# A change to a kernel

A Trainium2 kernel in raw Bass. Each change is traced through the code before it is run; then its result is given, and at the end why.

## The inputs

The reference program's inputs, by name, type and shape:

~~~text
L0_attn_a_x: float32 [8, 512, 128]
L0_attn_a_time_mix_k: float32 [1, 1, 128]
L0_attn_a_time_mix_v: float32 [1, 1, 128]
L0_attn_a_time_mix_r: float32 [1, 1, 128]
L0_attn_a_time_decay: float32 [128]
L0_attn_a_time_first: float32 [128]
L0_attn_a_Wk: float32 [128, 128]
L0_attn_a_Wv: float32 [128, 128]
L0_attn_a_Wr: float32 [128, 128]
L0_attn_a_Wo: float32 [128, 128]
L0_attn_b_Wq: float32 [128, 128]
L0_attn_b_Wk: float32 [128, 128]
L0_attn_b_Wv: float32 [128, 128]
L0_ffn_W1: float32 [8, 128, 512]
L0_ffn_b1: float32 [8, 512]
L0_ffn_W2: float32 [8, 512, 128]
L0_ffn_b2: float32 [8, 128]
L0_ffn_Wr: float32 [128, 8]
L0_ffn_br: float32 [8]
L1_attn_a_wqk: float32 [128, 128]
L1_attn_a_bqk: float32 [128]
L1_attn_a_gamma: float32 [2, 128]
L1_attn_a_beta: float32 [2, 128]
L1_attn_a_wv: float32 [128, 128]
L1_attn_a_bv: float32 [128]
L1_attn_a_rel_bias: float32 [32]
L1_attn_b_in_proj_w: float32 [512, 128]
L1_attn_b_conv_w: float32 [256, 1, 4]
L1_attn_b_conv_b: float32 [256]
L1_attn_b_x_proj_w: float32 [40, 256]
L1_attn_b_dt_proj_w: float32 [256, 8]
L1_attn_b_dt_proj_b: float32 [256]
L1_attn_b_A_log: float32 [256, 16]
L1_attn_b_D: float32 [256]
L1_attn_b_out_proj_w: float32 [128, 256]
L1_ffn_gate: float32 [128, 8]
L1_ffn_W1: float32 [8, 128, 256]
L1_ffn_b1: float32 [8, 256]
L1_ffn_W2: float32 [8, 256, 128]
L1_ffn_b2: float32 [8, 128]
~~~

## The kernel

This version passes the check below. Parts that the changes do not touch are left out, as marked.

~~~python
from contextlib import ExitStack
import math
import concourse.bass as bass
from concourse import mybir
F32 = mybir.dt.float32
F32R = mybir.dt.float32r
ALU = mybir.AluOpType
ACT = mybir.ActivationFunctionType
AX_X = mybir.AxisListType.X
P = 128
BATCHES = 8
S = 512
TILES = S // P
# ... lines 14 to 17 left out
def count(b, per, n):
    loop, constant = b
    return loop * (2 * per) + (constant * per + n)
def after(b, n):
    return b[0], b[1] + n
def credit(eng, sem, n):
    eng.nop().then_inc(sem, n)
class Steps:
    def __init__(self, eng, sem, per):
        self.eng, self.sem, self.per, self.n = eng, sem, per, 0
# ... lines 28 to 30 left out
    def mark(self, instruction):
        self.n += 1
        instruction.then_inc(self.sem, 1)
    def need(self):
        self.eng.wait_ge(self.sem, count(self.b, self.per, self.n))
# ... lines 36 to 38 left out
class Beside:
# ... lines 40 to 42 left out
    def until(self, turn):
        while self.turn <= turn:
            self.turn = next(self.steps, BATCHES * S)
def rows(b, tile=0, tiles=TILES):
    loop, constant = b
    return bass.ds(loop * (2 * S) + (constant * S + tile * P), tiles * P)
def by_tile(ap):
    return ap.rearrange("p (t d) -> p t d", t=TILES)
def over_batches(eng, body):
    with eng.Fori(0, BATCHES // 2) as loop:
        for half in range(2):
            body((loop, half))
def rounds(eng, body):
    body((0, 0), None, None)
    body((0, 1), (0, 0), None)
    with eng.Fori(0, (BATCHES - 2) // 2) as loop:
        for half in range(2):
            body((loop, half + 2), (loop, half + 1), (loop, half))
    body(None, (0, BATCHES - 1), (0, BATCHES - 2))
    body(None, None, (0, BATCHES - 1))
# ... lines 63 to 68 stand in the diff
    x = m.x[:, columns]
    for t in range(TILES):
        last = dve.bn_stats(m.bn[:, h, t, :], x[:, t * P:(t + 1) * P])
    steps.done(last)
    even, odd, mv, half = m.bn[:, h, :, 0:3], m.bn[:, h, :, 3:6], m.mean_var[:, h], m.half_stats
    dve.tensor_tensor(half[:, 0, :], even[:, :, 1], odd[:, :, 1], ALU.add)
    dve.tensor_tensor(half[:, 1, :], even[:, :, 1], odd[:, :, 1], ALU.subtract)
    steps.done(dve.tensor_tensor(half[:, 2, :], even[:, :, 2], odd[:, :, 2], ALU.add))
    dve.tensor_scalar(mv[:, :, 0], half[:, 0, :], 0.5, None, ALU.mult)
    dve.scalar_tensor_tensor(half[:, 3, :], half[:, 1, :], 0.25, half[:, 1, :], ALU.mult, ALU.mult)
    steps.done(dve.tensor_scalar(half[:, 4, :], half[:, 2, :], 1.0 / P, EPS, ALU.mult, ALU.add))
    dve.tensor_tensor(mv[:, :, 1], half[:, 3, :], half[:, 4, :], ALU.add).then_inc(s.stats, 1)
def normalise(pool, nc, m, s, b, stage):
    h = b[1] % 2
    mv, rstd = m.mean_var[:, h], m.rstd[:, h]
    pool.wait_ge(s.stats, count(b, 1, 8 * stage + 1))
    pool.tensor_tensor(rstd, mv[:, :, 1], m.minus_half[:, :], ALU.pow).then_inc(s.rstd, 1)
    pool.wait_ge(s.transposed, count(b, 1, 8 * stage + 1))
    wide = [P, TILES, P]
    pool.tensor_tensor(by_tile(m.xn[:, h, :]), by_tile(m.x[:, rows(b)]), mv[:, :, 0:1].to_broadcast(wide),
                       ALU.subtract).then_inc(s.centred, 1)
    pool.wait_ge(s.rstd, count(b, 1, 8 * stage + 1))
    pool.wait_ge(s.centred, count(b, 1, 8 * stage + 1))
    pool.tensor_tensor(by_tile(m.xn[:, h, :]), by_tile(m.xn[:, h, :]), rstd.unsqueeze(2).to_broadcast(wide),
                       ALU.mult).then_inc(s.normed, 1)
def transpose_batch(pe, nc, m, s, b, stage):
    pe.wait_ge(s.normed, count(b, 1, 8 * stage + 3))
    pe.wait_ge(s.xt, count(b, 1, 8 * stage + 1))
    for t in range(TILES):
        last = pe.transpose(m.bank[0][:, t * P:(t + 1) * P], m.xn[:, b[1] % 2, t * P:(t + 1) * P], m.ident[:, :])
# ... lines 99 to 102 left out
def xt_ready(eng, s, b, stage):
    eng.wait_ge(s.xt, count(b, 1, 8 * stage + 2))
def experts_tensor(pe, nc, m, s, f, stage):
    NB, E = f.blocks, 8
    outs = E + 1
    if f.use == 0:
        credit(pe, f.out, 3)
    def second_layer(b, u, e):
        h = b[1]
        pe.wait_ge(f.hidden, count(u, E * NB, (e + 1) * NB + 4))
        pe.wait_ge(f.added, count(u, outs, e + 1))
# ... lines 114 to 119 left out
    def body(b):
        u = after(b, BATCHES * f.use)
# ... lines 122 to 129 left out
        for e in range(E):
            if e == 0:
                pe.wait_ge(f.x_low, count(u, 1, 1))
            pe.wait_ge(f.split, 2 * E * f.use + E + e + 1)
            for j in range(NB):
# ... lines 135 to 139 left out
                pe.matmul(out, f.w_low[:, e, block], f.xh[:, h, :], start=False, stop=True).then_inc(f.first, 1)
# ... lines 141 to 144 left out
        for t in range(TILES):
            last = pe.transpose(m.bank[1][0:E, t * P:(t + 1) * P], m.gates[:, t, :], m.ident[:, :])
        last.then_inc(f.gates_turned, 1)
        pe.wait_ge(f.gates_kept, count(u, 1, 2))
        pe.wait_ge(f.added, count(u, outs, E + 1))
# ... lines 150 to 153 left out
    over_batches(pe, body)
def experts_scalar(act, nc, m, s, f, stage):
    NB, E = f.blocks, 8
    outs = E + 1
    if f.use == 0:
        credit(act, f.hidden, 4)
        credit(act, f.gates_kept, 1)
    def body(b):
        u = after(b, BATCHES * f.use)
        act.wait_ge(s.transposed, count(b, 1, 8 * stage + 3))
        act.activation(f.xh[:, b[1] % 2, :], m.bank[0][:, :], ACT.Copy).then_inc(f.x_high, 1)
        keep_transposed(act, nc, m, s, b, stage)
        act.wait_ge(f.shifted, count(u, 1, 1))
        act.activation(m.r_exp[:, :], m.r_d[:, :], ACT.Exp).then_inc(f.exps, 1)
        for e in range(E):
            act.wait_ge(f.out, count(u, outs, e + 2 if e >= 2 else e + 1))
            for j in range(NB):
                n = e * NB + j
                act.wait_ge(f.first, count(u, E * NB, n + 1))
                act.activation(f.hid[:, e % 2, j, :], m.bank[2 + n % 4][:, :], f.func,
                               bias=f.b1[:, n:n + 1]).then_inc(f.hidden, 1)
        act.wait_ge(f.gates_turned, count(u, 1, 1))
# ... lines 176 to 182 stand in the diff
    if f.use == 0:
        credit(dve, f.added, 2)
    steps = Steps(dve, f.steps, 8 + 3 if f.top == 1 else 21 + 3)
    def wide(column):
        return column.unsqueeze(2).to_broadcast([P, TILES, E])
    order = m.order[:, :].rearrange("p (t e) -> p t e", e=E)
    def first_largest(source, hot, peak, top):
        steps.done(dve.tensor_tensor(hot, source, wide(peak), ALU.is_equal))
        steps.done(dve.tensor_tensor(hot, hot, order, ALU.mult))
        steps.done(dve.reduce_max(top, hot, AX_X))
        steps.done(dve.tensor_tensor(hot, hot, wide(top), ALU.is_equal))
    def body(b):
        u = after(b, BATCHES * f.use)
# ... lines 196 to 234 left out
        for e in range(outs):
            dve.wait_ge(f.out, count(u, outs, e + 4))
            dve.wait_ge(f.added, count(u, outs, e + 2))
# ... lines 238 to 244 left out
            last.then_inc(f.added, 1)
# ... lines 246 to 249 left out
    dve.wait_ge(f.split, 2 * E * f.use + E)
    for e in range(E):
        dve.tensor_tensor(f.w_low[:, e, :], f.w1[:, e, :], f.w_high[:, e, :].bitcast(F32), ALU.subtract).then_inc(f.split, 1)
    over_batches(dve, body)
def rwkv_tensor(pe, nc, m, s, f, stage):
    pe.wait_ge(f.weights_mixed, 6)
    def body(new, now, former):
# ... lines 257 to 266 left out
        if now:
            pe.wait_ge(f.mixed, count(now, 1, 1))
            pe.wait_ge(f.added, count(now, 1, 1))
# ... lines 270 to 273 left out
def rwkv_scalar(act, nc, m, s, f, stage):
    act.wait_ge(f.decayed, 1)
    def body(new, now, former):
        if new:
# ... lines 278 to 281 left out
            for n, func, scale in ((0, ACT.Copy, 1.0), (1, ACT.Copy, 1.0), (2, ACT.Tanh, 0.5)):
                act.wait_ge(f.kvr, count(new, 3, n + 1))
                act.activation(f.kvr_kept[:, h, n, :], m.bank[2 + n][:, :], func, scale=scale).then_inc(f.kept, 1)
        if now:
# ... lines 286 to 288 left out
            act.activation(f.inverse[:, :], f.log[:, :], ACT.Exp, scale=-1.0).then_inc(f.inverses, 1)
# ... lines 290 to 295 left out
def rwkv_vector(dve, nc, m, s, f, stage):
    credit(dve, f.added, 1)
    steps = Steps(dve, f.steps, 3)
    ahead = Steps(dve, f.ahead_steps, 3)
    u = f.first[:, :]
    def body(new, now, former):
# ... lines 302 to 309 left out
        if former:
            dve.wait_ge(f.out, count(former, 1, 1))
            dve.tensor_tensor(m.x[:, rows(former)], m.bank[1][:, :], m.x[:, rows(former)], ALU.add).then_inc(f.added, 1)
# ... lines 313 to 328 left out
        if now:
            dve.wait_ge(f.terms, count(now, 1, 1))
            dve.wait_ge(f.scaled, count(now, 2, 2))
            steps.done(dve.tensor_tensor(f.num[:, :], f.ew[:, 1, :], f.num[:, :], ALU.add))
            steps.done(dve.scalar_tensor_tensor(f.num[:, :], tanh_r, 1.0, f.num[:, :], ALU.add, ALU.mult))
            dve.wait_ge(f.inverses, count(now, 1, 1))
            dve.scalar_tensor_tensor(f.rw[:, :], f.num[:, :], 0.5, f.inverse[:, :], ALU.mult, ALU.mult).then_inc(f.mixed, 1)
        if new:
            if former:
                dve.wait_ge(f.added, count(former, 1, 2))
            ahead.begin(new)
            take_statistics(dve, nc, m, s, after(new, 1), stage, ahead)
# ... lines 341 to 347 stand in the diff
            for n, total in ((0, f.sum_w), (1, f.sum_wv)):
                pool.wait_ge(f.sums, count(now, 2, n + 1))
                pool.tensor_tensor(f.ew[:, n, :], f.e[:, h, 2, :], total[:, h, 0:S], ALU.mult).then_inc(f.scaled, 1)
        if new:
            h = new[1] % 2
            pool.wait_ge(f.maxima, count(new, 1, 1))
            pool.tensor_tensor(f.d[:, h, 0, :], f.largest[:, h, 0:S], f.largest[:, h, 1:S + 1], ALU.subtract).then_inc(f.less_pool, 1)
            pool.wait_ge(f.tops, count(new, 1, 1))
            pool.tensor_tensor(f.d[:, h, 2, :], f.largest[:, h, 0:S], f.top[:, :], ALU.subtract).then_inc(f.less_pool, 1)
    rounds(pool, body)
NHEADS, HD = 16, 8
HALF_HEADS = NHEADS // 2
PAIRS = [(i, j) for i in range(3) for j in range(3)]
ONES = len(PAIRS) * HD
SLOTS = 16
RING = 3 + SLOTS * TILES
TAKE_QK = 4
STACKS = 16 * (2 * len(PAIRS) + 1)
def ring(b, n):
    return count(b, RING, 2 + n), 2 + (b[1] + n) % 2
def score_place(slot, tile, with_qk):
# ... lines 369 to 375 stand in the diff
    pool.wait_ge(f.stack_cleared, 2)
def heads_tensor(pe, nc, m, s, f, stage):
    credit(pe, f.scored, 4 * SLOTS)
    credit(pe, f.summed, 2)
    credit(pe, f.turned, 1)
    def take_qk(new, now):
        transpose_batch(pe, nc, m, s, new, stage)
        xt_ready(pe, s, new, stage)
        for n, w in ((0, f.wq), (1, f.wk)):
            value, bank = ring(now, 17 + n) if now else (n, 2 + n)
            pe.wait_ge(f.ring_read, value + 1)
            pe.matmul(m.bank[bank][:, :], w[:, :], m.xt[:, new[1] % 2, 1:S + 1], start=True, stop=True).then_inc(f.ring_made, 1)
# ... lines 388 to 417 left out
    def turn_maxima(b, half):
        pe.wait_ge(f.half_maxima, count(b, 2, half + 1))
        for t in range(TILES):
            last = pe.transpose(m.bank[0][0:HALF_HEADS, t * P:(t + 1) * P],
                                f.maxima[:, t, half * HALF_HEADS:(half + 1) * HALF_HEADS], m.ident[:, :])
        last.then_inc(f.maxima_turned, 1)
    def turn_sums(b, group):
        pe.wait_ge(f.out_kept, count(b, 4, group + 1 + 1))
        for t in range(TILES):
            last = pe.transpose(m.bank[0][:, t * P:(t + 1) * P], f.o[:, t * P:(t + 1) * P], m.ident[:, :])
        last.then_inc(f.turned, 1)
    def body(new, now, former):
        if now:
            take_v(now)
        for slot in range(SLOTS):
# ... lines 433 to 448 left out
            if former and slot == 2:
                pe.wait_ge(f.added, count(former, 4, 1))
                turn_maxima(former, 1)
            if slot in (6, 10, 14) and former:
# ... lines 453 to 455 left out
                pe.wait_ge(f.added, count(former, 4, group + 1))
# ... lines 457 to 459 left out
            if now and slot == 12:
                if former:
                    pe.wait_ge(f.added, count(former, 4, 3))
                turn_maxima(now, 0)
        if former:
            weighted_sums(former, SLOTS - 1)
            pe.wait_ge(f.added, count(former, 4, 4))
            turn_sums(former, 3)
    rounds(pe, body)
def heads_scalar(act, nc, m, s, f, stage):
# ... lines 470 to 480 left out
    def minus_maxima(b, half):
# ... lines 482 to 484 left out
        act.activation(f.less[:, 0, :], m.bank[0][0:HALF_HEADS, :], ACT.Copy, scale=-1.0).then_inc(f.less_highs, 1)
    def body(new, now, former):
        for slot in range(SLOTS):
            if slot == TAKE_QK and new:
                highs(new, now)
            if former:
                act.wait_ge(f.summed, count(former, SLOTS, slot + 1))
                for n in range(2):
                    act.wait_ge(f.scored, count(former, 2 * SLOTS, 4 * SLOTS + 2 * slot + n + 1))
                    act.activation(f.p[:, slot % 2, 2 * n:2 * n + 2, :], m.banks[:, 4 + 2 * n:6 + 2 * n, :], ACT.Exp,
                                   scale=1.0 / math.sqrt(HD)).then_inc(f.exps, 1)
# ... lines 496 to 508 left out
def heads_vector(dve, nc, m, s, f, stage):
    credit(dve, f.ring_read, 2)
    credit(dve, f.added, 1)
# ... lines 512 to 534 left out
    def add_sums(b, group):
# ... lines 536 to 542 left out
        dve.tensor_tensor(x, f.mean[:, :, :, :], x, ALU.add).then_inc(f.added, 1)
        dve.wait_ge(f.added, count(b, 4, group + 2))
# ... lines 545 to 560 left out
        if new:
            ahead_steps.b, ahead_steps.n = new, 0
            take_statistics(dve, nc, m, s, after(new, 1), stage, ahead_steps)
    ahead_steps = Steps(dve, f.ahead_steps, 3)
    dve.memset(f.v[:, :, :, :, :], 0.0).then_inc(f.cleared, 1)
    dve.wait_ge(f.cleared, 1)
    dve.memset(f.v[:, :, :, :, HD:HD + 1], 1.0).then_inc(f.cleared, 1)
    dve.wait_ge(f.cleared, 2)
    rounds(dve, body)
def heads_pool(pool, nc, m, s, f, stage):
    def less(b, half):
        pool.wait_ge(f.less_rests, count(b, 2, half + 1))
        pool.tensor_tensor(f.less[:, 1, :], f.less_rest[:, :], f.zero[0:HALF_HEADS, :].to_broadcast([HALF_HEADS, S]), ALU.add).then_inc(f.less_middles, 1)
# ... lines 574 to 580 stand in the diff
        if new:
            value = ring(now, 19)[0] if now else 2
            pool.wait_ge(f.ring_read, value + 2)
            pool.tensor_tensor(f.part[:, :, 1, :], f.rest[:, :, :], f.zero[:, :].unsqueeze(2).to_broadcast([P, 2, S]), ALU.add).then_inc(f.middles, 1)
            pool.wait_ge(f.middles, count(new, 1, 1))
# ... lines 586 to 591 stand in the diff
    rounds(pool, body)
def heads_sync(sp, nc, m, s, f, stage):
    def stack(b, half):
        h, heads = b[1] % 2, slice(half * HALF_HEADS, (half + 1) * HALF_HEADS)
        free = sp.to_reg(count(b, 2 * SLOTS, SLOTS * (half + 1)))
        sp.wait_ge(f.parted, count(b, 1, 1))
        sp.wait_ge(f.scored, free)
        rows_of = slice(half * HALF_HEADS * HD, (half + 1) * HALF_HEADS * HD)
        for pair, parts in enumerate(PAIRS):
            for n, stacked in ((0, f.qs), (1, f.ks)):
                sp.dma_start(stacked[pair * HD:(pair + 1) * HD, h, heads, :],
                             f.part[rows_of, n, parts[n], :]).then_inc(f.stacked[half], 16)
        sp.dma_start(f.qs[ONES:ONES + 3, h, heads, :], f.nothing[0:3, :].unsqueeze(1).to_broadcast([3, HALF_HEADS, S])).then_inc(f.stacked[half], 16)
    def lower(b, half):
        h, heads = b[1] % 2, slice(half * HALF_HEADS, (half + 1) * HALF_HEADS)
        sp.wait_ge(f.less_parted, count(b, 2, half + 1))
        for part in range(3):
            sp.dma_start(f.qs[ONES + part:ONES + part + 1, h, heads, :], f.less[:, part, :]).then_inc(f.lowered[half], 16)
# ... lines 610 to 618 left out
    sp.wait_ge(f.stack_cleared, 2)
    sp.wait_ge(f.zeroed, 1)
    rounds(sp, body)
# ... lines 622 to 626 left out
def laplace_tensor(pe, nc, m, s, f, stage):
    def body(new, now, former):
# ... lines 629 to 647 left out
        if now:
            h = now[1] % 2
            pe.wait_ge(f.values_made, count(now, 1, 1))
            pe.wait_ge(f.added, count(now, 1, 1))
# ... lines 652 to 659 left out
def laplace_scalar(act, nc, m, s, f, stage):
    steps = Steps(act, f.scalar_steps, 1)
    def body(new, now, former):
        if now:
# ... lines 664 to 670 left out
            act.activation(f.inverse[:, :], f.inverse[:, :], ACT.Exp, scale=-1.0).then_inc(f.inverses, 1)
# ... lines 672 to 684 left out
def laplace_vector(dve, nc, m, s, f, stage):
    credit(dve, f.added, 1)
# ... lines 687 to 689 left out
    def body(new, now, former):
        if former:
            dve.wait_ge(f.out, count(former, 1, 1))
            dve.tensor_tensor(m.x[:, rows(former)], m.bank[1][:, :], m.x[:, rows(former)], ALU.add).then_inc(f.added, 1)
        if new:
            if former:
                dve.wait_ge(f.added, count(former, 1, 2))
# ... lines 697 to 751 left out
def mamba_tensor(pe, nc, m, s, f, stage):
# ... lines 753 to 762 left out
    def add_states(b, first):
        half, within = first // GROUPS, first % GROUPS // QUAD
        if within == 0:
            pe.wait_ge(f.ended, count(b, HALVES, half + 1))
        pe.wait_ge(f.weighed, count(b, NG, first + QUAD + 8))
        for n in range(first, first + QUAD):
# ... lines 769 to 772 left out
    def prepare(b, former):
# ... lines 774 to 789 left out
        for part in range(HALVES):
            yield 9 + part
            pe.wait_ge(f.kept, count(b, KEPT, 2))
            if part and former:
                pe.wait_ge(f.added, count(former, 1, 2))
# ... lines 795 to 811 left out
    def result(b, new):
        pe.wait_ge(f.gated, count(b, 1, 1))
        pe.wait_ge(f.added, count(b, 1, 1))
        if new:
            pe.wait_ge(f.kept, count(new, KEPT, 2))
        else:
            pe.wait_ge(f.biased, 2 * BATCHES)
# ... lines 819 to 823 left out
    def body(new, now, former):
        steps = Beside(prepare(new, former)) if new else None
        for n in range(NG):
            if now:
                if n == 0:
                    pe.wait_ge(f.highs, count(now, 2, 2))
                    pe.wait_ge(f.lows, count(now, 2, 2))
                spread(now, n)
            if steps:
                steps.until(n)
            if former and n == 2:
                add_states(former, NG - QUAD)
            if now and n >= 6 and n % QUAD == 2:
                add_states(now, n - 6)
            if former and not new and n == 8:
                result(former, None)
    pe.wait_ge(f.chosen, 1)
    pe.wait_ge(f.taps_folded, 2 * TAPS)
    rounds(pe, body)
def mamba_scalar(act, nc, m, s, f, stage):
    credit(act, f.decays, 2)
    act.activation(f.rates[:, :], f.rates[:, :], ACT.Exp).then_inc(f.rate_exps, 1)
    act.wait_ge(f.rates_ready, 1)
    steps = Steps(act, f.scalar_steps, 2)
    def prepare(b):
        h = b[1] % 2
        yield 4
        act.wait_ge(s.transposed, count(b, 1, 8 * stage + 3))
        act.activation(f.xt[:, h, TAPS - 1:], m.bank[0][:, :], ACT.Copy).then_inc(s.xt, 1)
        for half in range(HALVES):
            yield 6 + half
            act.wait_ge(f.inner, count(b, 4, half + 1))
            act.activation(f.x_tanh[:, half, :], m.bank[1 - half][:, :], ACT.Tanh, bias=f.taps[:, half, TAPS:TAPS + 1])
            act.activation(f.conv[:, half, :], m.bank[1 - half][:, :], ACT.Identity, bias=f.taps[:, half, TAPS:TAPS + 1]).then_inc(f.kept, 1)
        for half in range(HALVES):
            yield 10 + half
            act.wait_ge(f.inner, count(b, 4, half + 3))
            act.activation(f.z_half[:, half, :], m.bank[half][:, :], ACT.Copy, scale=0.5)
            act.activation(f.z_tanh[:, half, :], m.bank[half][:, :], ACT.Tanh, scale=0.5).then_inc(f.kept, 1)
# ... lines 863 to 878 left out
        steps.mark(act.activation(f.small[:, :, :], f.small[:, :, :], ACT.Exp, scale=-1.0))
# ... lines 880 to 888 left out
    def body(new, now, former):
        beside = Beside(prepare(new)) if new else None
        for n in range(NG):
            if now:
# ... lines 893 to 896 left out
                act.activation(f.keep[:, n % 4, :], m.bank[2 + n % 2][:, :], ACT.Exp,
                               scale=f.rates[:, col:col + 1]).then_inc(f.decays, 1)
# ... lines 899 to 901 left out
def mamba_vector(dve, nc, m, s, f, stage):
# ... lines 903 to 918 left out
    credit(dve, f.added, 1)
# ... lines 920 to 976 left out
    def body(new, now, former):
        beside = Beside(prepare(new, former)) if new else None
        for n in range(NG):
# ... lines 980 to 985 left out
            if former:
# ... lines 987 to 991 left out
                if n == 10:
                    dve.wait_ge(f.out, count(former, 1, 1))
                    dve.tensor_tensor(m.x[:, rows(former)], m.bank[1][:, :], m.x[:, rows(former)], ALU.add).then_inc(f.added, 1)
            if beside:
                beside.until(n)
            if now and n == 20:
                end(now, 0)
            if new and n == 12:
                if former:
                    dve.wait_ge(f.added, count(former, 1, 2))
                steps.begin(new)
                take_statistics(dve, nc, m, s, after(new, 1), stage, steps)
    rounds(dve, body)
def mamba_pool(pool, nc, m, s, f, stage):
# ... lines 1006 to 1012 stand in the diff
                if now[1] or n >= 8:
                    pool.wait_ge(f.summed, count(now, NG // QUAD, n // QUAD - 1))
                pool.tensor_tensor(f.hc[:, n % 8, :], f.state[:, n % 4, :], f.bc[:, now[1] % 2, 1, :], ALU.mult).then_inc(f.weighed, 1)
    pool.memset(f.xt[:, :, 0:TAPS - 1], 0.0).then_inc(f.padded, 1)
    rounds(pool, body)
def mamba_sync(sp, nc, a, f):
    sp.dma_start(f.raw, a["choose"]).then_inc(f.raw_loaded, 16)
    sp.dma_start(f.wide_taps, a["wide_taps"].partition_broadcast(P)).then_inc(f.wide_loaded, 16)
RWKV, HEADS, LAPLACE, MAMBA, TOP1, TOP2 = "rwkv heads laplace mamba top1 top2".split()
STAGES = [RWKV, TOP1, HEADS, TOP1, LAPLACE, TOP2, MAMBA, TOP2]
WINDOW = S + P
def laplace_buffers(tmp, f):
# ... lines 1025 to 1027 left out
def laplace_constants(nc, a, sb, sem, loads, setup, m):
    f = Names()
    f.values, f.shared, f.queries, f.keys, f.scores, f.values_made, f.added = (
        sem("lap_" + n) for n in "values shared queries keys scores values_made added".split())
    f.weights, f.out, f.values_biased, f.value_gates, f.gates, f.arguments, f.sizes = (
        sem("lap_" + n) for n in "weights out values_biased value_gates gates arguments sizes".split())
    f.gelus, f.steps, f.row, f.row_kept, f.rows_stored, f.skewed = (
        sem("lap_" + n) for n in "gelus steps row row_kept rows_stored skewed".split())
    f.signs, f.absolutes, f.phis, f.halves, f.inverses, f.ahead_steps, f.scalar_steps = (
        sem("lap_" + n) for n in "signs absolutes phis halves inverses ahead_steps scalar_steps".split())
    f.wqk, f.wv, f.bqk, f.gb = sb("wqk", [P, P]), sb("wv", [P, P]), sb("bqk", [P, 1]), sb("gb", [P, 4])
    f.bv, f.toeplitz, f.causal = sb("bv", [P, S]), sb("toeplitz", [P, S]), sb("causal", [P, P])
    buckets, table, row = sb("buckets", [32, WINDOW]), sb("table", [32, 1]), sb("bias_row", [1, WINDOW])
    loads += [(f.wqk[:, :], a["wqk"]), (f.wv[:, :], a["wv"]), (f.bqk[:, :], a["bqk"]), (f.gb[:, :], a["gb"]),
              (f.bv[:, :], a["bv"].partition_broadcast(P)), (f.causal[:, :], a["causal"]),
              (buckets[:, :], a["buckets"]), (table[:, :], a["table"])]
    scratch = nc.dram_tensor("bias_rows", (P * WINDOW,), F32)
    half = WINDOW // 2
    def look_up(pe):
# ... lines 1047 to 1052 stand in the diff
            last = dve.tensor_scalar(row[:, n * half:(n + 1) * half], m.bank[6 + n][0:1, 0:half],
                                     math.sqrt(P) / DEVIATION, -CENTRE / DEVIATION, ALU.mult, ALU.add)
        last.then_inc(f.row_kept, 1)
    def skew(sp):
        sp.wait_ge(f.row_kept, 1)
# ... lines 1058 to 1066 stand in the diff
    f.weights_mixed, f.decayed, f.kvr, f.kept, f.mixed, f.added, f.out = (
        sem("rwkv_" + n) for n in "weights_mixed decayed kvr kept mixed added out".split())
    f.less, f.less_pool, f.exps, f.below, f.logs, f.inverses, f.steps = (
        sem("rwkv_" + n) for n in "less less_pool exps below logs inverses steps".split())
    f.maxima, f.tops, f.sums, f.scaled, f.decay_exp, f.mixes, f.prepared = (
        sem("rwkv_" + n) for n in "maxima tops sums scaled decay_exp mixes prepared".split())
    f.terms, f.ahead_steps = sem("rwkv_terms"), sem("rwkv_ahead_steps")
    f.w_now, f.w_before, f.wo = sb("w_now", [P, 3, P]), sb("w_before", [P, 3, P]), sb("wo", [P, P])
    f.mix, f.unmix, f.decay, f.first = sb("mix", [P, 3]), sb("unmix", [P, 3]), sb("decay", [P, 2]), sb("first", [P, 1])
    f.kvr_kept = tmp("kvr_kept", [P, 2, 3, S])
    f.largest, f.sum_w, f.sum_wv = (tmp(n, [P, 2, S + 1]) for n in ("largest", "sum_w", "sum_wv"))
    f.top, f.ev, f.num, f.den, f.log, f.inverse, f.rw = (tmp("rwkv_" + n, [P, S]) for n in "top ev num den log inverse rw".split())
    f.d, f.e, f.ew = tmp("less", [P, 2, 4, S]), tmp("exps", [P, 2, 4, S]), tmp("rwkv_ew", [P, 2, S])
    loads += [(f.w_now[:, :, :], a["wkvr"]), (f.wo[:, :], a["wo"]), (f.mix[:, :], a["mix"]), (f.decay[:, 0:1], a["decay"]),
              (f.first[:, :], a["first"])]
    def decay_scalar(act):
        act.activation(f.decay[:, 1:2], f.decay[:, 0:1], ACT.Exp).then_inc(f.decay_exp, 1)
    def mix_vector(dve):
        dve.wait_ge(f.decay_exp, 1)
        dve.tensor_scalar(f.decay[:, 1:2], f.decay[:, 1:2], -1.0, None, ALU.mult).then_inc(f.decayed, 1)
        dve.tensor_scalar(f.unmix[:, :], f.mix[:, :], -1.0, 1.0, ALU.mult, ALU.add).then_inc(f.mixes, 1)
        dve.wait_ge(f.mixes, 1)
        for n in range(3):
            dve.tensor_scalar(f.w_before[:, n, :], f.w_now[:, n, :], f.unmix[:, n:n + 1], None, ALU.mult).then_inc(f.weights_mixed, 1)
        dve.wait_ge(f.weights_mixed, 3)
        for n in range(3):
            dve.tensor_scalar(f.w_now[:, n, :], f.w_now[:, n, :], f.mix[:, n:n + 1], None, ALU.mult).then_inc(f.weights_mixed, 1)
        dve.memset(f.largest[:, :, 0:1], -BIG)
        dve.memset(f.sum_w[:, :, 0:1], 0.0)
        dve.memset(f.sum_wv[:, :, 0:1], 0.0).then_inc(f.prepared, 1)
        dve.wait_ge(f.prepared, 1)
        dve.wait_ge(f.decayed, 1)
    setup.scalar.append(decay_scalar)
    setup.vector.append(mix_vector)
    return f
def mamba_memory(nc, a, sb, tmp, sem, loads):
    f = Names()
    f.decays, f.spread, f.driven, f.weighed, f.summed, f.inner, f.x_made = (
        sem("mamba_" + n) for n in "decays spread driven weighed summed inner x_made".split())
    f.kept, f.projected, f.ended, f.delta_made, f.highs, f.lows, f.gated = (
        sem("mamba_" + n) for n in "kept projected ended delta_made highs lows gated".split())
    f.added, f.out, f.chosen, f.rates_ready, f.scalar_steps, f.biased, f.logs = (
        sem("mamba_" + n) for n in "added out chosen rates_ready scalar_steps biased logs".split())
    f.deltas, f.inputs, f.states, f.steps, f.series_steps, f.rate_exps, f.raw_loaded = (
        sem("mamba_" + n) for n in "deltas inputs states steps series_steps rate_exps raw_loaded".split())
    f.wide_loaded, f.taps_halved, f.taps_folded, f.padded = (
        sem("mamba_" + n) for n in "wide_loaded taps_halved taps_folded padded".split())
# ... lines 1114 to 1129 left out
    loads += [(f.w_in[:, :, :], a["w_in"]), (f.w_dt[:, :, :], a["w_dt"]), (f.w_bc[:, :, :, :], a["w_bc"]),
# ... lines 1131 to 1134 left out
def heads_weights(a, sb, sem, loads):
    f = Names()
    f.scored, f.summed, f.turned, f.ring_read, f.ring_made, f.exps, f.out_kept = (
        sem("heads_" + n) for n in "scored summed turned ring_read ring_made exps out_kept".split())
    f.half_maxima, f.maxima_turned, f.highs, f.less_highs, f.steps, f.ahead_steps, f.less_rests = (
        sem("heads_" + n) for n in "half_maxima maxima_turned highs less_highs steps ahead_steps less_rests".split())
    f.added, f.middles, f.parted, f.less_middles, f.less_parted, f.stacked0, f.stacked1 = (
        sem("heads_" + n) for n in "added middles parted less_middles less_parted stacked0 stacked1".split())
    f.lowered0, f.lowered1, f.cleared, f.stack_cleared = (
        sem("heads_" + n) for n in "lowered0 lowered1 cleared stack_cleared".split())
    f.stacked, f.lowered = (f.stacked0, f.stacked1), (f.lowered0, f.lowered1)
    f.zeroed = sem("heads_zeroed")
    f.wq, f.wk, f.wv = (sb("h_w" + n, [P, P]) for n in "qkv")
    loads += [(f.wq[:, :], a["h_wq"]), (f.wk[:, :], a["h_wk"]), (f.wv[:, :], a["h_wv"])]
# ... lines 1149 to 1159 left out
def build(nc, a, out, stages):
    ctx = ExitStack()
    with ctx:
        def sem(name):
            return ctx.enter_context(nc.semaphore(name))
        def into(stack):
            return lambda name, shape, dtype=F32: stack.enter_context(nc.sbuf_tensor(name, shape, dtype))
        sb = into(ctx)
        m = Names()
        m.banks = ctx.enter_context(nc.psum_tensor("banks", [P, 8, 512], F32))
        m.bank = [m.banks[:, i, :] for i in range(8)]
        m.x = sb("x", [P, BATCHES * S])
        m.ident = sb("ident", [P, P])
        m.minus_half = sb("minus_half", [P, TILES])
        m.bn = sb("bn", [P, 2, TILES, 6])
        m.mean_var = sb("mean_var", [P, 2, TILES, 2])
        m.half_stats = sb("half_stats", [P, 5, TILES])
        m.rstd = sb("rstd", [P, 2, TILES])
        m.xn = sb("xn", [P, 2, S])
        m.xt = sb("xt", [P, 2, S + 1])
        m.order = sb("order", [P, TILES * 8])
        m.r_l, m.r_d, m.r_exp, m.r_hot, m.r_two = (sb(n, [P, TILES * 8]) for n in ("r_l", "r_d", "r_exp", "r_hot", "r_two"))
        m.r_col = sb("r_col", [P, 3, TILES])
# ... lines 1183 to 1200 stand in the diff
                sem(pre + "_" + name) for name in "gates_kept logits first hidden out added gates".split())
            w.gates_turned, w.shifted, w.exps, w.steps = (
                sem(pre + "_" + name) for name in "gates_turned shifted exps steps".split())
            w.split, w.x_high, w.x_low = (sem(pre + "_" + name) for name in "split x_high x_low".split())
            w.w1 = into(pre + "w1", [P, 8, blocks * P])
            w.w2 = into(pre + "w2", [P, 8 * blocks * P])
            w.b1 = into(pre + "b1", [P, 8 * blocks])
            w.b2 = into(pre + "b2", [8, P])
            w.wr = into(pre + "wr", [P, 8])
            take += [(w.w1[:, :, :], a[pre + "w1"].rearrange("e d f -> d e f")),
                     (w.w2[:, :].rearrange("p (e j d) -> p e j d", e=8, j=blocks), a[pre + "w2"].rearrange("e (j p) d -> p e j d", p=P)),
                     (w.b1[:, :], a[pre + "b1"]), (w.b2[:, :], a[pre + "b2"]), (w.wr[:, :], a[pre + "wr"])]
            return w
        def experts_plan(n, w, blocks, top, func):
            f = Names()
            f.blocks, f.top, f.func, f.use = blocks, top, func, stages[:n].count(stages[n])
# ... lines 1217 to 1220 left out
            f.gates_kept, f.logits, f.first, f.hidden, f.out, f.added = (
                w.gates_kept, w.logits, w.first, w.hidden, w.out, w.added)
            f.gates, f.gates_turned, f.shifted, f.exps, f.steps = w.gates, w.gates_turned, w.shifted, w.exps, w.steps
            with ExitStack() as own:
                if top == 1:
                    f.xh, f.xl = w.xh, w.xl
                else:
                    f.xh, f.xl = (into(own)(f"{name}{n}", [P, 2, S], F32R) for name in ("x_high", "x_low"))
                f.hid = into(own)(f"hid{n}", [P, 2, blocks, S])
                f.w_high, f.w_low = (into(own)(f"{name}{n}", [P, 8, blocks * P], F32R) for name in ("w_high", "w_low"))
            plans[n] = (f, experts_tensor, experts_scalar, experts_vector, experts_pool)
        if LAPLACE in stages:
            lap = laplace_constants(nc, a, sb, sem, loads, setup, m)
        with ExitStack() as early:
            if TOP1 in stages:
                w = experts_weights("t1", 4, into(early), loads)
                br = into(early)("t1br", [P, TILES * 8])
                w.br = br[:, :]
                w.xh, w.xl = (into(early)(name, [P, 2, S], F32R) for name in ("x_high", "x_low"))
                loads.append((w.br, a["t1br"].partition_broadcast(P)))
            if HEADS in stages:
# ... lines 1242 to 1248 stand in the diff
                    heads_buffers(into(own), heads)
                    plans[stages.index(HEADS)] = (heads, heads_tensor, heads_scalar, heads_vector, heads_pool)
            for n, kind in enumerate(stages):
                if kind == TOP1:
                    experts_plan(n, w, 4, 1, ACT.Gelu)
        if TOP2 in stages:
            w = experts_weights("t2", 2, sb, late_loads)
        if MAMBA in stages:
            with ExitStack() as own:
                mamba = mamba_memory(nc, a, sb, into(own), sem, late_loads)
                plans[stages.index(MAMBA)] = (mamba, mamba_tensor, mamba_scalar, mamba_vector, mamba_pool)
        for n, kind in enumerate(stages):
            if kind == TOP2:
                experts_plan(n, w, 2, 2, ACT.Relu)
        if LAPLACE in stages:
            with ExitStack() as own:
                laplace_buffers(into(own), lap)
                plans[stages.index(LAPLACE)] = (lap, laplace_tensor, laplace_scalar, laplace_vector, experts_pool)
        block = ctx.enter_context(nc.Block())
        def between(eng, n):
            eng.drain().then_inc(s.stage, 1)
# ... lines 1270 to 1290 stand in the diff
                if kind == HEADS:
# ... lines 1292 to 1314 stand in the diff
                do(act)
            for n, (f, _, scalar, _, _) in enumerate(plans):
                arrived(act, stages[n], n)
                scalar(act, nc, m, s, f, n)
# ... lines 1319 to 1346 stand in the diff
def lay_out(i, np):
    def f(v):
        return np.ascontiguousarray(np.asarray(v))
    d = {"x": f(i["L0_attn_a_x"]), "ident": np.eye(P, dtype=np.float32)}
    d["order"] = f(np.tile(np.arange(8, 0, -1, dtype=np.float32), (P, TILES)))
    for pre, w1, b1, w2, b2, wr in (("t1", "L0_ffn_W1", "L0_ffn_b1", "L0_ffn_W2", "L0_ffn_b2", "L0_ffn_Wr"),
                                    ("t2", "L1_ffn_W1", "L1_ffn_b1", "L1_ffn_W2", "L1_ffn_b2", "L1_ffn_gate")):
        d[pre + "w1"], d[pre + "w2"], d[pre + "b2"], d[pre + "wr"] = f(i[w1]), f(i[w2]), f(i[b2]), f(i[wr])
        d[pre + "b1"] = f(np.asarray(i[b1]).reshape(-1, P).T)
    d["wqk"], d["wv"], d["table"] = f(i["L1_attn_a_wqk"]), f(i["L1_attn_a_wv"]), f(i["L1_attn_a_rel_bias"]).reshape(32, 1)
    d["bqk"] = f(i["L1_attn_a_bqk"]).reshape(P, 1)
    d["gb"] = f(np.concatenate([np.asarray(i["L1_attn_a_gamma"]), np.asarray(i["L1_attn_a_beta"])]).T)
    d["bv"] = f(np.tile(np.asarray(i["L1_attn_a_bv"]), TILES))
# ... lines 1360 to 1368 left out
    d["decay"], d["first"] = f(i["L0_attn_a_time_decay"]).reshape(P, 1), f(i["L0_attn_a_time_first"]).reshape(P, 1)
# ... lines 1370 to 1391 left out
def kernel(**inputs):
# ... lines 1393 to 1398 left out
    out = nc.dram_tensor("out_x", (BATCHES, S, P), F32, kind="ExternalOutput").ap()
# ... lines 1400 to 1402 left out
~~~

## The check

Each version is built for the chip and then run in the instruction-level simulator with its race detector on. The run must end, and the outputs must be finite and agree with the reference within bounds. A version can fail by a data race, a semaphore race, a deadlock, NaN or inf, wrong values, a read of memory that it has not written, or a refusal by the build. The simulator fills memory that was never written with NaN and refuses most reads of bytes that still belong to an earlier tile.

## Change 1, to the kernel above

~~~diff
--- before.py
+++ after.py
@@ -63,6 +63,8 @@
 def take_statistics(dve, nc, m, s, b, stage, steps):
     loop, n = b
     first = loop * (2 * S) + n * S if n < 2 else (loop * 2 + n) % BATCHES * S
+    if stage == 0:
+        dve.wait_ge(s.x_loaded, 16 * (BATCHES - 1))
     dve.wait_ge(s.normed, count(b, 1, 8 * stage + 1))
     statistics_of(dve, nc, m, s, bass.ds(first, S), n % 2, steps)
 def statistics_of(dve, nc, m, s, columns, h, steps):
@@ -176,7 +178,10 @@
         act.activation(m.gates_t[0:E, :], m.bank[1][0:E, :], ACT.Copy).then_inc(f.gates_kept, 1)
     over_batches(act, body)
 def experts_pool(pool, nc, m, s, f, stage):
-    over_batches(pool, lambda b: normalise(pool, nc, m, s, b, stage))
+    normalise(pool, nc, m, s, (0, 1), stage)
+    with pool.Fori(0, BATCHES // 2 - 1) as loop:
+        for n in range(2, 4):
+            normalise(pool, nc, m, s, (loop, n), stage)
 def experts_vector(dve, nc, m, s, f, stage):
     E = 8
     outs = E + 1
@@ -341,7 +346,7 @@
     rounds(dve, body)
 def rwkv_pool(pool, nc, m, s, f, stage):
     def body(new, now, former):
-        if new:
+        if new and new[1]:
             normalise(pool, nc, m, s, new, stage)
         if now:
             h = now[1] % 2
@@ -369,7 +374,7 @@
     n = 1 + slot * TILES + tile
     return n + 2 if slot >= TAKE_QK and with_qk else n
 def heads_fill(pool, s, f, stage):
-    pool.wait_ge(s.normed, BATCHES * stage + 2)
+    pool.wait_ge(s.normed, BATCHES * stage + 3)
     pool.memset(f.qs[64:P, :, :, :], 0.0).then_inc(f.stack_cleared, 1)
     pool.wait_ge(f.stack_cleared, 1)
     pool.memset(f.ks[64:P, :, :, :], 1.0).then_inc(f.stack_cleared, 1)
@@ -574,7 +579,7 @@
         pool.wait_ge(f.less_middles, count(b, 2, half + 1))
         pool.tensor_tensor(f.less[:, 2, :], f.less_rest[:, :], f.less[:, 1, :], ALU.subtract).then_inc(f.less_parted, 1)
     def body(new, now, former):
-        if new:
+        if new and new[1]:
             normalise(pool, nc, m, s, new, stage)
         if former:
             less(former, 1)
@@ -586,6 +591,7 @@
             pool.tensor_tensor(f.part[:, :, 2, :], f.rest[:, :, :], f.part[:, :, 1, :], ALU.subtract).then_inc(f.parted, 1)
         if now:
             less(now, 0)
+    pool.wait_ge(s.normed, BATCHES * stage + 3)
     pool.memset(f.nothing[:, :], 0.0)
     pool.memset(f.zero[:, :], 0.0).then_inc(f.zeroed, 1)
     pool.wait_ge(f.zeroed, 1)
@@ -1006,7 +1012,7 @@
     credit(pool, f.weighed, 8)
     def body(new, now, former):
         for n in range(NG):
-            if new and n == 0:
+            if new and new[1] and n == 0:
                 normalise(pool, nc, m, s, new, stage)
             if now:
                 pool.wait_ge(f.states, count(now, NG, n + 1 + 4))
@@ -1047,6 +1053,7 @@
         for n in range(2):
             last = pe.matmul(m.bank[6 + n][0:1, 0:half], table[:, :], buckets[:, n * half:(n + 1) * half], start=True, stop=True)
         last.then_inc(f.row, 1)
+        pe.wait_ge(f.row_kept, 1)
     def scale(dve):
         dve.wait_ge(f.row, 1)
         for n in range(2):
@@ -1058,9 +1065,9 @@
         sp.dma_start(bass.AP(tensor=scratch, offset=0, ap=[[WINDOW, P], [1, WINDOW]]), row[0:1, :].unsqueeze(1).to_broadcast([1, P, WINDOW])).then_inc(f.rows_stored, 16)
         sp.wait_ge(f.rows_stored, 16)
         sp.dma_start(f.toeplitz[:, :], bass.AP(tensor=scratch, offset=P - 1, ap=[[WINDOW - 1, P], [1, S]])).then_inc(f.skewed, 16)
-    setup.tensor.append(look_up)
-    setup.vector.append(scale)
-    setup.sync.append(skew)
+    setup.late_tensor.append(look_up)
+    setup.late_vector.append(scale)
+    setup.late_sync.append(skew)
     return f
 def rwkv_memory(nc, a, sb, tmp, sem, loads, setup, m):
     f = Names()
@@ -1183,18 +1190,19 @@
         m.gates = sb("gates", [P, TILES, 8])
         m.gates_t = sb("gates_t", [8, S])
         s = Names()
+        s.first_loaded, s.x_loaded = sem("s_first_loaded"), sem("s_x_loaded")
         s.loaded, s.filled, s.stats, s.rstd, s.centred, s.normed, s.transposed = (
             sem("s_" + n) for n in "loaded filled stats rstd centred normed transposed".split())
         s.xt, s.first_steps, s.stage, s.stored, s.late = (
             sem("s_" + n) for n in "xt first_steps stage stored late".split())
-        loads, late_loads = [], []
+        first_loads, loads, late_loads = [], [], []
         x_view = a["x"].rearrange("b (t p) d -> p b t d", p=P)
-        for b in range(BATCHES):
-            loads.append((by_tile(m.x[:, b * S:(b + 1) * S]), x_view[:, b]))
-        loads += [(m.ident[:, :], a["ident"]), (m.order[:, :], a["order"])]
+        x_loads = [(by_tile(m.x[:, b * S:(b + 1) * S]), x_view[:, b]) for b in range(BATCHES)]
+        first_loads += [x_loads[0], (m.ident[:, :], a["ident"])]
+        loads.append((m.order[:, :], a["order"]))
         plans = [None] * len(stages)
         setup = Names()
-        setup.tensor, setup.vector, setup.scalar, setup.sync = [], [], [], []
+        setup.vector, setup.scalar, setup.late_tensor, setup.late_vector, setup.late_sync = [], [], [], [], []
         def experts_weights(pre, blocks, into, take):
             w = Names()
             w.gates_kept, w.logits, w.first, w.hidden, w.out, w.added, w.gates = (
@@ -1242,7 +1250,7 @@
                 heads = heads_weights(a, into(early), sem, loads)
             if RWKV in stages:
                 with ExitStack() as own:
-                    f = rwkv_memory(nc, a, into(early), into(own), sem, loads, setup, m)
+                    f = rwkv_memory(nc, a, into(early), into(own), sem, first_loads, setup, m)
                     plans[stages.index(RWKV)] = (f, rwkv_tensor, rwkv_scalar, rwkv_vector, rwkv_pool)
             if HEADS in stages:
                 with ExitStack() as own:
@@ -1270,21 +1278,29 @@
             eng.wait_ge(s.stage, 4 * (n + 1))
         late = max([n + 1 for n, kind in enumerate(stages) if kind in (RWKV, TOP1, HEADS)], default=0)
         filling = stages.index(HEADS) - 1 if HEADS in stages else None
+        all_loaded = 1 if stages[0] == RWKV and len(stages) > 1 else 0
         def arrived(eng, kind, n):
+            if n == all_loaded:
+                eng.wait_ge(s.loaded, 16 * len(loads))
             if kind in (TOP2, MAMBA) and late_loads:
                 eng.wait_ge(s.late, 16 * len(late_loads))
         @block.sync
         def _(sp):
+            for tile, dram in first_loads:
+                sp.dma_start(tile, dram).then_inc(s.first_loaded, 16)
+            for tile, dram in x_loads[1:]:
+                sp.dma_start(tile, dram).then_inc(s.x_loaded, 16)
             for tile, dram in loads:
                 sp.dma_start(tile, dram).then_inc(s.loaded, 16)
-            for do in setup.sync:
-                do(sp)
             if late_loads and late == 0:
                 for tile, dram in late_loads:
                     sp.dma_start(tile, dram).then_inc(s.late, 16)
             for n, kind in enumerate(stages):
                 if n:
                     sp.wait_ge(s.stage, 4 * n)
+                if n == all_loaded:
+                    for do in setup.late_sync:
+                        do(sp)
                 if n == late and n:
                     for tile, dram in late_loads:
                         sp.dma_start(tile, dram).then_inc(s.late, 16)
@@ -1292,23 +1308,28 @@
                     heads_sync(sp, nc, m, s, heads, n)
                 if kind == MAMBA:
                     mamba_sync(sp, nc, a, mamba)
-            sp.wait_ge(s.stage, 4 * len(stages))
+            last = plans[-1][0]
             for b in range(BATCHES):
+                if stages[-1] in (TOP1, TOP2):
+                    sp.wait_ge(last.added, 9 * (BATCHES * last.use + b + 1) + 2)
+                elif b == 0:
+                    sp.wait_ge(s.stage, 4 * len(stages))
                 sp.dma_start(out.rearrange("b (t p) d -> p b t d", p=P)[:, b], by_tile(m.x[:, b * S:(b + 1) * S])).then_inc(s.stored, 16)
             sp.wait_ge(s.stored, 16 * BATCHES)
         @block.tensor
         def _(pe):
-            pe.wait_ge(s.loaded, 16 * len(loads))
+            pe.wait_ge(s.first_loaded, 16 * len(first_loads))
             credit(pe, s.transposed, 2)
-            for do in setup.tensor:
-                do(pe)
             for n, (f, tensor, _, _, _) in enumerate(plans):
                 arrived(pe, stages[n], n)
+                if n == all_loaded:
+                    for do in setup.late_tensor:
+                        do(pe)
                 tensor(pe, nc, m, s, f, n)
                 between(pe, n)
         @block.scalar
         def _(act):
-            act.wait_ge(s.loaded, 16 * len(loads))
+            act.wait_ge(s.first_loaded, 16 * len(first_loads))
             act.wait_ge(s.filled, 1)
             credit(act, s.xt, 1)
             for do in setup.scalar:
@@ -1319,28 +1340,34 @@
                 between(act, n)
         @block.vector
         def _(dve):
-            dve.wait_ge(s.loaded, 16 * len(loads))
+            dve.wait_ge(s.first_loaded, 16 * len(first_loads))
             first = Steps(dve, s.first_steps, 3)
             first.begin((0, 0))
+            statistics_of(dve, nc, m, s, bass.ds(0, S), 0, first)
             for do in setup.vector:
                 do(dve)
-            statistics_of(dve, nc, m, s, bass.ds(0, S), 0, first)
             for n, (f, _, _, vector, _) in enumerate(plans):
                 arrived(dve, stages[n], n)
+                if n == all_loaded:
+                    for do in setup.late_vector:
+                        do(dve)
                 vector(dve, nc, m, s, f, n)
                 between(dve, n)
         @block.gpsimd
         def _(pool):
-            pool.wait_ge(s.loaded, 16 * len(loads))
+            pool.wait_ge(s.first_loaded, 16 * len(first_loads))
             pool.memset(m.minus_half[:, :], -0.5)
             pool.memset(m.xt[:, :, 0:1], 0.0).then_inc(s.filled, 1)
             pool.wait_ge(s.filled, 1)
             credit(pool, s.normed, 2)
+            normalise(pool, nc, m, s, (0, 0), 0)
             if filling == -1:
                 heads_fill(pool, s, heads, 0)
             for n, (f, _, _, _, run) in enumerate(plans):
                 arrived(pool, stages[n], n)
                 run(pool, nc, m, s, f, n)
+                if n + 1 < len(stages):
+                    normalise(pool, nc, m, s, (0, 0), n + 1)
                 if filling == n:
                     heads_fill(pool, s, heads, n + 1)
                 between(pool, n)
~~~

### Trace

1. The diff, in order.
- `take_statistics`: at stage 0, DVE also waits for `s.x_loaded` at 16*7 = 112.
- `experts_pool`, `rwkv_pool`, `heads_pool`, `mamba_pool`: batch 0 is no longer normalised inside the stage.
- `heads_fill` and the head of `heads_pool`: a wait for `s.normed` at 8*stage+3.
- Laplace: `look_up` (banks 6, 7), `scale` and `skew` become late work; PE also waits for `f.row_kept`.
- Loads split into `first_loads`, `x_loads`, `loads`; two new semaphores; RWKV weights go to `first_loads`.
- `arrived` waits for `s.loaded` at stage `all_loaded` = 1.
- Stores wait per batch on `last.added`.
- DVE takes the first statistics before `setup.vector`; Pool normalises batch 0 before stage 0 and, after each `run`, batch 0 of the next stage.

2. Does each batch get normalised exactly once? `rounds` gives `new` = (0,0), (0,1), then (loop,2), (loop,3) for loop 0..2. `new[1]` is zero only for the first. `experts_pool` runs (0,1), then (0,2), (0,3) up to (2,2), (2,3), which are batches 1 to 7. `count((2,3),1,·)` adds 2*2+3 = 7, and `rows` starts at 2*1024+3*512 = 3584, batch 7. With batch 0 from outside, that is eight per stage, in order.

3. Can the first normalisation start? Pool credits `s.normed` with 2, then waits for `s.stats` at 1. DVE supplies this after `first_loaded`, with no wait on Pool. It waits for `s.transposed` at 1; PE credits 2 after `first_loaded`. ACT needs `s.filled`, which Pool increments earlier. `normed` becomes 3, what the first `transpose_batch` wants. No cycle forms here.

4. Does an early batch 0 of stage n+1 overwrite live data? Take n = 0. It waits for `stats` at 9, made by DVE in stage 0 when `new` is batch 7: `after` gives (2,4), and `first` = (4+4)%8*S = 0. RWKV's shown order waits for `added` of former batch 5 first, so batch 0 of `m.x` is final. The write of `xn` half 0 waits for `transposed` at 9, which is credit 2 plus seven transposes: batch 6, the previous user of half 0, has been read. Half 1 (batch 7) is untouched.

5. Could DVE overwrite `mean_var` half 0 while Pool reads it? The next writer is batch 2 of stage n+1, waiting for `normed` at 8(n+1)+3, exactly the early normalisation's increment. `rstd` half 0 is rewritten by Pool after batch 7's normalisation intervened, with the `centred` and `rstd` waits, the same spacing as inside a loop. These tiles are persistent, so no stage-local buffer is reused.

6. Does Pool's work before `between` make a stage cycle? For batch 0 of n+1 it needs stats and transposes of stage n only. PE and DVE produce those before their own `between`. For n = 7 the guard `n + 1 < len(stages)` skips it. Closed.

7. `heads_fill`: it runs after stage 1's `run` and after the normalisation for stage 2. The wait is 8*2+3 = 19 = credit 2 + 16 + 1, already produced by Pool. It is later than the old 18, so it orders `qs` and `ks` memsets no earlier than before. The same 19 opens `heads_pool`; both waits are reachable.

8. Are the inputs present in stage 0? `x_loads[0]` and `m.ident` are in `first_loads`; `rwkv_memory` extends its list in place with `wkvr`, `wo`, `mix`, `decay` and `first`. The length is taken inside the block, after all appends. `m.order` is read by `experts_vector`, stage 1 or later. Batches 1 to 7 of `m.x` are first read by `statistics_of` behind the full 112, since an intermediate DMA count proves nothing by the Trainium skill's page on DMA. Pool reads them after `stats`, so it inherits that order.

9. Who reads `loads` tiles? TOP1, heads and Laplace weights, all after `arrived(…, 1)` on PE, ACT, DVE and Pool. Could these DMAs, now in flight during stage 0, fall on RWKV temporaries? TOP1 and heads weights are in `early`, and Laplace constants in `ctx`; RWKV temporaries sit in `own` on top of both while they live. They are disjoint. `late_loads`, which reuse the early region, start at n = 4 after `s.stage` reaches 16.

10. Late Laplace setup at n = 1. PE has passed stage count 4, so every engine has drained and banks 6 and 7 have no reader. `table` and `buckets` are covered by `s.loaded`. Each matmul gives 320 columns, inside one bank. DVE waits for `f.row`, copies both halves and increments `row_kept`; PE then proceeds. DVE reaches `scale` before any wait on PE's stage-1 work, so PE's wait closes without a cycle. PE's later writes to banks 6 and 7 follow the reads; the Trainium skill's PSUM page makes that order by bank necessary.

11. SP at n = 1 runs `skew`: `row_kept`, store, wait 16, reload into `toeplitz`. Nothing in stage 1 needs SP, and heads work comes after stage 8. The consumer's wait on `f.skewed` lies in lines left out; the semaphore and increment are unchanged. `setup.tensor` and `setup.sync` have no remaining shown user. RWKV uses only `scalar` and `vector`, which still exist.

12. DVE's new order: `statistics_of` touches `bn`, `half_stats` and `mean_var`, while `mix_vector` touches RWKV tiles. `f.decay` is multiplied only after `decay_exp`. No shared operand exists.

13. Early stores: `last.use` = 1. `added` has credit 2 and nine increments per batch. After batch b it is 2 + 9(8+b+1): 83 for b = 0, 119 for b = 4, 146 for b = 7. The waits are exactly these. Does anything alter that batch afterwards? The adds in lines 238 to 244 are left out; the chain `added` at `e + 2` serialises nine steps whose last increment is the one awaited. The statistics that may follow only read `m.x`. DVE's later adds go to other batches, and the final `stored` wait is kept at 128.

14. Resources and operands: two more semaphores bring the named ones to roughly 150, below the 256 on the core, of which some are reserved. No tile or new engine operand form is added.

15. Weighing: no suspicion leads to a failure. The riskiest new access is the store of `m.x` batch b while the last stage still runs, closed by `sp.wait_ge(last.added, 9 * (BATCHES * last.use + b + 1) + 2)`. Next is Pool's early write of `xn` half 0, closed by the `s.transposed` wait. The remaining doubt rests with left-out lines of the experts' add and Laplace's use of `skewed`. The forecast is a pass.

Verdict before the run: it passes the check (chance of passing: 86 in 100).

### Result

The version failed with a data race.

~~~text
RaceCondition: Single-core race (core 0)
READ(m_xt) without proper synchronization with prior op WRITE(m_xt) which is Pool instruction #239, but this READ is only synchronized with Pool instructions through #238.
Prior Instruction I-14838 :  PL Memset out=[dt.float32@m_xt_set:[[1030, 128], [515, 2], [1, 3]]] mode=Const constant=0  update:S[mamba_padded]++1
Current Instruction I-4705 :  PE Matmult wait:S[s_xt]>=50 out=[dt.float32@banks_set+512:[[4096, 128], [1, 512]]] in=[dt.float32@m_xt_set:[[1030, 128], [1, 512]], dt.float32@w_tap_set:[[1024, 128], [1, 128]]] start_tensor_calc=True stop_tensor_calc=False tile_size=(128, 128) tile_position=(0, 0) 
~~~

## Trying a fix

The message says that PE's matmul I-4705 reads `f.xt`, columns 0 to 2 included, after `s.xt` reached 50, while Pool's memset of those columns, instruction #239, is unordered with it; PE knows Pool only through #238. The count 50 is 8*6+2, batch 0 of stage 6. Before the change Pool ran this memset first and then normalised that batch, so its `s.normed` increment covered the memset. The new call `normalise(pool, nc, m, s, (0, 0), n + 1)` runs before `between`, hence before `mamba_pool`, and the condition `new[1]` drops the inner one. `f.padded` is incremented, but no printed line waits for it. PE needs that wait before `rounds`. The memset cannot move ahead, since `f.xt` may reuse memory of earlier stages. The memsets in `heads_fill` and `heads_pool` have their waits in `heads_sync`.

~~~diff
--- before.py
+++ after.py
@@ -844,4 +844,5 @@
             if former and not new and n == 8:
                 result(former, None)
+    pe.wait_ge(f.padded, 1)
     pe.wait_ge(f.chosen, 1)
     pe.wait_ge(f.taps_folded, 2 * TAPS)
~~~

The wait orders every `f.xt` read by PE after the one memset. Pool issues that memset before `rounds`, with no dependence on PE's stage 6 work, so no cycle arises, and the single increment gives exactly 1. ACT writes only from column TAPS - 1 on. The remaining risk is a fault behind this one, in the rest of stage 6 or in stage 7 with its early stores; their printed counts fit. Chance of passing: 88 in 100.

The patched version passed the check.

The run confirms that the wait on `f.padded` closes the race and exposes nothing behind it; the patched version was not run on a chip. It cures the fault and gives up no part of the change. Only PE waits, once, before its stage 6 `rounds`. That the memset "cannot move ahead" was not tested: where `f.xt` lies is a guess at left-out lines of `mamba_memory`.

## Why change 1 failed

The Trainium skill's overview says that engines synchronise only through semaphores. The message shows the rest by its count of Pool instructions: the increment that completes with one of Pool's instructions can cover what Pool did before it, never what comes behind it. Before the change PE's wait for `s.normed` at 8*6+3 = 51 protected these columns. A chip has the same unordered pair, so stale padding could be read there. Batch 0's transposes and ACT's copy come first, so a visible error may be rare; not run.

The trace in hindsight. No step visited `mamba_pool`'s memset. Step 2 counted that each batch is normalised once, and step 4 asked only whether the early `normalise` overwrites live data. Neither asked what the old position of batch 0's `normalise` ordered. The two printed waits before PE's `rounds` name `f.chosen` and `f.taps_folded`, and the patched version adds the missing third.

The diff also gave a hint that the order of memsets and batch 0's `normalise` changes. It adds `pool.wait_ge(s.normed, BATCHES * stage + 3)` before the memsets of `heads_pool`, while `mamba_pool` gets nothing. The same wait in `mamba_pool` would not have closed this race, since it holds Pool and not PE. Of that wait in `heads_pool`, step 7 asked only whether it is reachable.

Step 15 therefore named the wrong riskiest accesses: the stores and the `xn` half 0 write, with nothing on the padding. The recounts in steps 2, 4, 5, 7, 10 and 13 hold. Step 14's figure of about 150 semaphores holds too: the printed `sem` names come to 150.

To carry over. When an instruction that raises a shared semaphore is moved earlier on its queue, list the reads and writes that used to stand before it on that queue and now stand behind it, and find for each the wait by which a conflicting access on another engine is now ordered.
